# A change to a kernel

A Trainium2 kernel in Tile. Each change is traced through the code before it is run; then its result is given, and at the end why.

## The inputs

From the reference program:

~~~python
kernel_name = 'mk_adj_ffn_d1_adj_256_0109b4'
~~~

The reference program's inputs, by name, type and shape:

~~~text
x: float32 [32, 512, 256]
adj: int32 [512, 512]
L0_gnn_mlp1_w: float32 [256, 512]
L0_gnn_mlp1_b: float32 [512]
L0_gnn_mlp2_w: float32 [512, 256]
L0_gnn_mlp2_b: float32 [256]
L0_gnn_W_fc: float32 [512, 512]
L0_gnn_a_fc: float32 [1024, 1]
L0_gnn_W_hand: float32 [256, 256]
L0_gnn_a_hand: float32 [512, 1]
L0_ffn_W_fx: float32 [256, 512]
L0_ffn_b_fx: float32 [512]
L0_ffn_W_x: float32 [256, 512]
L0_ffn_b_x: float32 [512]
L0_ffn_W_slice: float32 [64, 64]
L0_ffn_b_slice: float32 [64]
L0_ffn_W_q: float32 [64, 64]
L0_ffn_W_k: float32 [64, 64]
L0_ffn_W_v: float32 [64, 64]
L0_ffn_W_out: float32 [512, 256]
L0_ffn_b_out: float32 [256]
L0_ffn_temperature: float32 [1, 8, 1, 1]
~~~

## The kernel

This version passes the check below.

~~~python
from contextlib import ExitStack
import concourse.bass as bass
import concourse.tile as tile
from concourse import mybir
from concourse.masks import make_identity
from concourse._compat import with_exitstack
F32 = mybir.dt.float32
I32 = mybir.dt.int32
AF = mybir.ActivationFunctionType
OP = mybir.AluOpType
AX = mybir.AxisListType
P = 128
ALPHA = 0.2
MASKED = -4.5e16
@with_exitstack
def adj_ffn_kernel(
    ctx: ExitStack,
    tc: tile.TileContext,
    x,
    adj,
    mlp1_w,
    mlp1_b,
    mlp2_w,
    mlp2_b,
    W_fc,
    a_fc,
    W_hand,
    a_hand,
    W_fx,
    b_fx,
    W_x,
    b_x,
    W_slice,
    b_slice,
    W_q,
    W_k,
    W_v,
    W_out,
    b_out,
    temperature,
    out,
):
    nc = tc.nc
    B, N, D = x.shape
    HID = mlp1_w.shape[1]
    NT = N // P
    KD = D // P
    KH = HID // P
    HEADS = temperature.shape[1]
    G = W_slice.shape[1]
    C = W_slice.shape[0]
    INNER = HEADS * C
    NP = INNER // P
    assert G == C == 64 and HEADS * G == 512 and N == 512 and HID == 512 and D == 256
    const = ctx.enter_context(tc.tile_pool(name="const", bufs=1))
    psum = ctx.enter_context(tc.tile_pool(name="psum", bufs=2, space=bass.MemoryType.PSUM))
    def ts(i, n=P):
        return slice(i * n, (i + 1) * n)
    def mm_tile(shape):
        return psum.tile(shape, F32, tag="mm", name="mm", bufs=4)
    def tr_tile(shape):
        return psum.tile(shape, F32, tag="tr", name="tr", bufs=2)
    def sm_tile(shape):
        return psum.tile(shape, F32, tag="sm", name="sm", bufs=2)
    def bcast_dram(ap, n):
        return bass.AP(tensor=ap.tensor, offset=ap.offset, ap=[[0, P], [1, n]])
    xin = ctx.enter_context(tc.tile_pool(name="xin", bufs=3))
    xt = {}
    def load_x(b):
        if b < B:
            xt[b] = xin.tile([P, NT, D], F32, name="xt")
            nc.sync.dma_start(xt[b], x[b].rearrange("(t p) d -> p t d", p=P))
    load_x(0)
    w1 = const.tile([P, KD, HID], F32, name="w1")
    nc.sync.dma_start(w1, mlp1_w.rearrange("(k p) f -> p k f", p=P))
    b1 = const.tile([P, KH], F32, name="b1")
    nc.scalar.dma_start(b1, mlp1_b.rearrange("(m p) -> p m", p=P))
    wfc = const.tile([P, KH, HID], F32, name="wfc")
    nc.scalar.dma_start(wfc, W_fc.rearrange("(k p) f -> p k f", p=P))
    w2 = const.tile([P, KH, D], F32, name="w2")
    nc.sync.dma_start(w2, mlp2_w.rearrange("(k p) f -> p k f", p=P))
    b2 = const.tile([P, KD], F32, name="b2")
    nc.scalar.dma_start(b2, mlp2_b.rearrange("(m p) -> p m", p=P))
    wh = const.tile([P, KD, D], F32, name="wh")
    nc.sync.dma_start(wh, W_hand.rearrange("(k p) f -> p k f", p=P))
    wfx = const.tile([P, KD, INNER], F32, name="wfx")
    nc.scalar.dma_start(wfx, W_fx.rearrange("(k p) f -> p k f", p=P))
    bfx = const.tile([1, INNER], F32, name="bfx")
    nc.scalar.dma_start(bfx, b_fx[None, :])
    bout = const.tile([P, D], F32, name="bout")
    nc.sync.dma_start(bout, bcast_dram(b_out, D))
    ident = const.tile([P, P], F32, name="ident")
    make_identity(nc, ident)
    ones = const.tile([P, 1], F32, name="ones")
    nc.vector.memset(ones, 1.0)
    neg1 = const.tile([P, 1], F32, name="neg1")
    nc.vector.memset(neg1, -1.0)
    mhalf = const.tile([P, NT], F32, name="mhalf")
    nc.vector.memset(mhalf, -0.5)
    def block_diag(name, src):
        t = const.tile([P, P], F32, name=name)
        nc.vector.memset(t, 0.0)
        for s in range(2):
            nc.sync.dma_start(t[ts(s, C), ts(s, C)], src)
        return t
    wq2 = block_diag("wq2", W_q)
    wk2 = block_diag("wk2", W_k)
    tokbd = const.tile([P, NP, P], F32, name="tokbd")
    nc.gpsimd.memset(tokbd, 0.0)
    attbd = const.tile([P, NP, P], F32, name="attbd")
    nc.gpsimd.memset(attbd, 0.0)
    wa1 = const.tile([P, KH, 2], F32, name="wa1")
    wa2 = const.tile([P, KD, 2], F32, name="wa2")
    mbias = const.tile([P, NT, N], F32, name="mbias")
    weff = const.tile([P, KD, INNER], F32, name="weff")
    beff = const.tile([P, INNER], F32, name="beff")
    wvo = const.tile([P, NP, D], F32, name="wvo")
    with tc.tile_pool(name="setup", bufs=1) as sp:
        for w, a, wa, kk, width in ((wfc, a_fc, wa1, KH, HID), (wh, a_hand, wa2, KD, D)):
            ab = sp.tile([P, 2, HID], F32, tag="ab", name="ab", bufs=2)
            nc.sync.dma_start(
                ab[:, :, :width],
                bass.AP(tensor=a.tensor, offset=a.offset, ap=[[0, P], [width, 2], [1, width]]),
            )
            for k in range(kk):
                for s in range(2):
                    scr = sp.tile([P, HID], F32, tag="scr", name="scr", bufs=2)
                    nc.vector.scalar_tensor_tensor(
                        scr[:, :width], w[:, k, :], 1.0, ab[:, s, :width],
                        op0=OP.mult, op1=OP.mult, accum_out=wa[:, k, s : s + 1],
                    )
        adjt = sp.tile([P, NT, N], I32, name="adjt")
        nc.sync.dma_start(adjt, adj.rearrange("(t p) j -> p t j", p=P))
        for t in range(NT):
            nc.vector.tensor_scalar(mbias[:, t, :], adjt[:, t, :], 0.0, None, op0=OP.is_gt)
            nc.vector.tensor_scalar(
                mbias[:, t, :], mbias[:, t, :], -1.0, -MASKED, op0=OP.add, op1=OP.mult
            )
        temp = sp.tile([P, HEADS], F32, name="temp")
        nc.sync.dma_start(temp, bcast_dram(temperature, HEADS))
        nc.vector.tensor_scalar(temp, temp, 0.1, 5.0, op0=OP.max, op1=OP.min)
        rtemp = sp.tile([P, HEADS], F32, name="rtemp")
        nc.vector.reciprocal(rtemp, temp)
        rtemp_b = rtemp[:, :, None].to_broadcast([P, HEADS, G])
        ws2 = sp.tile([P, P], F32, name="ws2")
        nc.vector.memset(ws2, 0.0)
        for s in range(2):
            nc.sync.dma_start(ws2[ts(s, C), ts(s, G)], W_slice)
        wx = sp.tile([P, KD, INNER], F32, name="wx")
        nc.sync.dma_start(wx, W_x.rearrange("(k p) f -> p k f", p=P))
        bxc = sp.tile([P, NP], F32, name="bxc")
        nc.scalar.dma_start(bxc, b_x.rearrange("(m p) -> p m", p=P))
        bsl = sp.tile([P, G], F32, name="bsl")
        nc.scalar.dma_start(bsl, bcast_dram(b_slice, G))
        for k in range(KD):
            pt = tr_tile([P, INNER])
            for p in range(NP):
                nc.tensor.transpose(pt[:, ts(p)], wx[:, k, ts(p)], ident)
            wxT = sp.tile([P, INNER], F32, tag="wxT", name="wxT", bufs=2)
            nc.scalar.copy(wxT, pt)
            pw = mm_tile([P, INNER])
            for p in range(NP):
                nc.tensor.matmul(pw[:, ts(p)], wxT[:, ts(p)], ws2, start=True, stop=True)
            nc.vector.tensor_tensor(
                weff[:, k, :].rearrange("p (h g) -> p h g", g=G),
                pw.rearrange("p (h g) -> p h g", g=G), rtemp_b, op=OP.mult,
            )
        pb = mm_tile([P, INNER])
        for p in range(NP):
            bxb = sp.tile([P, P], F32, tag="bxb", name="bxb", bufs=2)
            nc.vector.tensor_copy(bxb, bxc[:, p : p + 1].to_broadcast([P, P]))
            nc.tensor.matmul(pb[:, ts(p)], bxb, ws2, start=True, stop=True)
        beff3 = beff.rearrange("p (h g) -> p h g", g=G)
        nc.vector.tensor_tensor(
            beff3, pb.rearrange("p (h g) -> p h g", g=G),
            bsl[:, None, :].to_broadcast([P, HEADS, G]), op=OP.add,
        )
        nc.vector.tensor_tensor(beff3, beff3, rtemp_b, op=OP.mult)
        wv2 = sp.tile([P, P], F32, name="wv2")
        nc.vector.memset(wv2, 0.0)
        for s in range(2):
            nc.sync.dma_start(wv2[ts(s, C), ts(s, C)], W_v)
        wo = sp.tile([P, NP, D], F32, name="wo")
        nc.scalar.dma_start(wo, W_out.rearrange("(k p) f -> p k f", p=P))
        pt = tr_tile([P, P])
        nc.tensor.transpose(pt, wv2, ident)
        wv2T = sp.tile([P, P], F32, name="wv2T")
        nc.scalar.copy(wv2T, pt)
        for p in range(NP):
            pv = mm_tile([P, D])
            nc.tensor.matmul(pv, wv2T, wo[:, p, :], start=True, stop=True)
            nc.vector.tensor_copy(wvo[:, p, :], pv)
    work = ctx.enter_context(tc.tile_pool(name="work", bufs=1))
    small = ctx.enter_context(tc.tile_pool(name="small", bufs=3))
    def big(name):
        return work.tile([P, 4, 512], F32, tag="big", name=name, bufs=6)
    def med(name, shape=(P, 4, 256)):
        return work.tile(list(shape), F32, tag="med", name=name, bufs=8)
    def layernorm(src, dst):
        st = small.tile([P, NT, nc.vector.BN_STATS_DIM], F32, name="st")
        mv = small.tile([P, NT, nc.vector.BN_AGGR_DIM], F32, name="mv")
        for t in range(NT):
            nc.vector.bn_stats(st[:, t, :], src[:, t, :])
        for t in range(NT):
            nc.vector.bn_aggr(mv[:, t, :], st[:, t, :])
        rstd = small.tile([P, NT], F32, name="rstd")
        nc.gpsimd.tensor_scalar(rstd, mv[:, :, 1], 1e-5, None, op0=OP.add)
        nc.gpsimd.tensor_tensor(rstd, rstd, mhalf, op=OP.pow)
        for t in range(NT):
            nc.vector.tensor_scalar(
                dst[:, t, :D], src[:, t, :], mv[:, t, 0:1], rstd[:, t : t + 1],
                op0=OP.subtract, op1=OP.mult,
            )
    def transpose_features(src, dst):
        for k in range(KD):
            pt = tr_tile([P, N])
            for t in range(NT):
                nc.tensor.transpose(pt[:, ts(t)], src[:, t, ts(k)], ident)
            if k % 2:
                nc.vector.tensor_copy(dst[:, k, :], pt)
            else:
                nc.scalar.copy(dst[:, k, :], pt)
    def logit_columns(srcT, wa, kk):
        pf = sm_tile([P, NT, 2])
        for t in range(NT):
            for k in range(kk):
                nc.tensor.matmul(
                    pf[:, t, :], srcT[:, k, ts(t)], wa[:, k, :], start=(k == 0), stop=(k == kk - 1)
                )
        f = small.tile([P, NT, 2], F32, name="f")
        nc.vector.tensor_copy(f, pf)
        return f
    def elu_elu(t, m):
        nc.vector.tensor_scalar(m, t, 0.0, None, op0=OP.min)
        nc.scalar.activation(m, m, AF.Exp)
        nc.scalar.activation(m, m, AF.Exp, bias=neg1)
        nc.vector.scalar_tensor_tensor(t, m, -1.0, t, op0=OP.add, op1=OP.max)
    o1Ts = {}
    def front(b):
        load_x(b + 1)
        xn = med("xn")
        layernorm(xt[b], xn)
        yield
        xnT = med("xnT", (P, KD, N))
        transpose_features(xn, xnT)
        yield
        o0T = work.tile([P, KH, N], F32, name="o0T", bufs=1)
        for m in range(KH):
            pm = mm_tile([P, N])
            for k in range(KD):
                nc.tensor.matmul(
                    pm, w1[:, k, ts(m)], xnT[:, k, :], start=(k == 0), stop=(k == KD - 1)
                )
            nc.scalar.activation(o0T[:, m, :], pm, AF.Relu, bias=b1[:, m : m + 1])
            yield
        f = logit_columns(o0T, wa1, KH)
        h = big("h")
        for t in range(NT):
            pm = mm_tile([P, HID])
            for k in range(KH):
                nc.tensor.matmul(
                    pm, o0T[:, k, ts(t)], wfc[:, k, :], start=(k == 0), stop=(k == KH - 1)
                )
            if t % 2:
                nc.vector.tensor_copy(h[:, t, :], pm)
            else:
                nc.scalar.copy(h[:, t, :], pm)
            if t == 0:
                fm = small.tile([P, 1], F32, name="fm")
                nc.vector.tensor_reduce(fm, f[:, :, 1], axis=AX.X, op=OP.max)
            if t == 1:
                pf = sm_tile([P, P])
                nc.tensor.transpose(pf, fm.to_broadcast([P, P]), ident)
                f2m = small.tile([P, 1], F32, name="f2m")
                nc.vector.tensor_reduce(f2m, pf, axis=AX.X, op=OP.max)
                ex = small.tile([P, 4, NT], F32, name="ex")
                beta = 1.0 - ALPHA
                sc = small.tile([P, NT], F32, name="sc")
                nc.vector.tensor_scalar(sc, f[:, :, 0], f2m, None, op0=OP.add)
                nc.vector.tensor_scalar(ex[:, 0], sc, beta, 0.0, op0=OP.mult, op1=OP.min)
                nc.vector.tensor_scalar(ex[:, 1], sc, -beta, 0.0, op0=OP.mult, op1=OP.min)
                nc.vector.tensor_scalar(ex[:, 2], f[:, :, 1], f2m, None, op0=OP.subtract)
                nc.vector.tensor_scalar(
                    ex[:, 3], f[:, :, 1], f2m, ALPHA, op0=OP.subtract, op1=OP.mult
                )
                nc.scalar.activation(ex, ex, AF.Exp)
            if t == 3:
                acb = work.tile([P, 2, N], F32, name="acb", bufs=1)
                for s in range(2):
                    pt = tr_tile([P, N])
                    for i in range(NT):
                        nc.tensor.transpose(
                            pt[:, ts(i)], ex[:, s, i : i + 1].to_broadcast([P, P]), ident
                        )
                    nc.scalar.copy(acb[:, s, :], pt)
            yield
        pT = big("pT")
        for j in range(NT):
            nc.vector.tensor_scalar(
                pT[:, j, :], acb[:, 1, :], ex[:, 3, j : j + 1], None, op0=OP.mult
            )
            nc.vector.scalar_tensor_tensor(
                pT[:, j, :], acb[:, 0, :], ex[:, 2, j : j + 1], pT[:, j, :],
                op0=OP.mult, op1=OP.max,
            )
        yield
        o1T = big("o1T")
        o1Ts[b] = o1T
        pd = sm_tile([P, NT])
        late = []
        def finish(i, u):
            pt = tr_tile([P, KH, P])
            for m in range(KH):
                nc.tensor.transpose(pt[:, m, :], u[:, ts(m)], ident)
            nc.vector.tensor_tensor(o1T[:, :, ts(i)], pt, o0T[:, :, ts(i)], op=OP.add)
        for i in range(NT):
            for j in range(NT):
                nc.tensor.matmul(
                    pd[:, i : i + 1], pT[:, j, ts(i)], ones, start=(j == 0), stop=(j == NT - 1)
                )
        rd = small.tile([P, NT], F32, name="rd")
        nc.vector.reciprocal(rd, pd)
        for i in range(NT):
            pm = mm_tile([P, HID])
            for j in range(NT):
                nc.tensor.matmul(
                    pm, pT[:, j, ts(i)], h[:, j, :], start=(j == 0), stop=(j == NT - 1)
                )
            u = work.tile([P, HID], F32, name="u", bufs=2)
            m = work.tile([P, HID], F32, name="m", bufs=2)
            nc.vector.tensor_scalar(u, pm, rd[:, i : i + 1], None, op0=OP.mult)
            elu_elu(u, m)
            late.append((i, u))
            yield
            if i:
                finish(*late.pop(0))
        yield
        finish(*late.pop(0))
        yield
    def back(b):
        o1T = o1Ts.pop(b)
        o2T = med("o2T", (P, KD, N))
        for m in range(KD):
            pm = mm_tile([P, N])
            for k in range(KH):
                nc.tensor.matmul(
                    pm, w2[:, k, ts(m)], o1T[:, k, :], start=(k == 0), stop=(k == KH - 1)
                )
            nc.scalar.activation(o2T[:, m, :], pm, AF.Relu, bias=b2[:, m : m + 1])
            yield
        f = logit_columns(o2T, wa2, KD)
        h = med("h2")
        for t2 in range(NT // 2):
            pm = mm_tile([P, 2, D])
            for s in range(2):
                for k in range(KD):
                    nc.tensor.matmul(
                        pm[:, s, :], o2T[:, k, ts(2 * t2 + s)], wh[:, k, :],
                        start=(k == 0), stop=(k == KD - 1),
                    )
            nc.vector.tensor_copy(h[:, ts(t2, 2), :], pm)
        f2b = work.tile([P, N], F32, name="f2b", bufs=1)
        pt = tr_tile([P, N])
        for j in range(NT):
            nc.tensor.transpose(pt[:, ts(j)], f[:, j, 1:2].to_broadcast([P, P]), ident)
        nc.scalar.copy(f2b, pt)
        yield
        r2 = med("r2")
        for t2 in range(NT // 2):
            pt = tr_tile([P, 2, D])
            for s in range(2):
                for k in range(KD):
                    nc.tensor.transpose(pt[:, s, ts(k)], o2T[:, k, ts(2 * t2 + s)], ident)
            nc.scalar.copy(r2[:, ts(t2, 2), :], pt)
        yield
        pT = big("p2T")
        den = small.tile([P, NT], F32, name="den")
        nmax = small.tile([P, NT], F32, name="nmax")
        late = []
        def turn(i, e):
            pt = tr_tile([P, NT, P])
            for j in range(NT):
                nc.tensor.transpose(pt[:, j, :], e[:, ts(j)], ident)
            if i % 2:
                nc.vector.tensor_copy(pT[:, :, ts(i)], pt)
            else:
                nc.scalar.copy(pT[:, :, ts(i)], pt)
        for i in range(NT):
            e = work.tile([P, N], F32, name="e", bufs=2)
            nc.vector.scalar_tensor_tensor(
                e, f2b, f[:, i, 0:1], mbias[:, i, :], op0=OP.add, op1=OP.add
            )
            nc.vector.scalar_tensor_tensor(e, e, ALPHA, e, op0=OP.mult, op1=OP.max)
            nc.vector.tensor_reduce(
                nmax[:, i : i + 1], e, axis=AX.X, op=OP.max, negate=True
            )
            nc.scalar.activation(
                e, e, AF.Exp, bias=nmax[:, i : i + 1], accum_out=den[:, i : i + 1]
            )
            late.append((i, e))
            yield
            if i:
                turn(*late.pop(0))
        yield
        turn(*late.pop(0))
        rd = small.tile([P, NT], F32, name="rd2")
        nc.vector.reciprocal(rd, den)
        yield
        x1 = work.tile([P, NT, D], F32, name="x1", bufs=1)
        for i2 in range(NT // 2):
            pm = mm_tile([P, 2, D])
            for s in range(2):
                i = 2 * i2 + s
                for j in range(NT):
                    nc.tensor.matmul(
                        pm[:, s, :], pT[:, j, ts(i)], h[:, j, :], start=(j == 0), stop=(j == NT - 1)
                    )
            u = work.tile([P, 2, D], F32, name="u", bufs=2)
            m = work.tile([P, 2, D], F32, name="m", bufs=2)
            for s in range(2):
                i = 2 * i2 + s
                nc.scalar.activation(u[:, s, :], pm[:, s, :], AF.Copy, scale=rd[:, i : i + 1])
            elu_elu(u, m)
            nc.vector.tensor_tensor(u, u, r2[:, ts(i2, 2), :], op=OP.add)
            nc.vector.scalar_tensor_tensor(
                x1[:, ts(i2, 2), :], u, 0.0, xt[b][:, ts(i2, 2), :], op0=OP.max, op1=OP.add
            )
            yield
        xn = work.tile([P, NT, D + 1], F32, name="xn2", bufs=1)
        nc.gpsimd.memset(xn[:, :, D : D + 1], 1.0)
        layernorm(x1, xn)
        nc.gpsimd.tensor_tensor(
            x1, x1, bout[:, None, :].to_broadcast([P, NT, D]), op=OP.add
        )
        yield
        xnT = med("xn2T", (P, KD, N))
        transpose_features(xn, xnT)
        yield
        w = big("w")
        wT = big("wT")
        late = []
        def turn_w(t):
            pt = tr_tile([P, NP, P])
            for p in range(NP):
                nc.tensor.transpose(pt[:, p, :], w[:, t, ts(p)], ident)
            nc.scalar.copy(wT[:, :, ts(t)], pt)
        for t in range(NT):
            pm = mm_tile([P, INNER])
            for k in range(KD):
                nc.tensor.matmul(
                    pm, xnT[:, k, ts(t)], weff[:, k, :], start=(k == 0), stop=(k == KD - 1)
                )
            wt = w[:, t, :]
            w3 = wt.rearrange("p (h g) -> p h g", g=G)
            nc.vector.tensor_tensor(wt, pm, beff, op=OP.add)
            mx = small.tile([P, HEADS], F32, name="mx")
            nc.vector.tensor_reduce(mx, w3, axis=AX.X, op=OP.max)
            nc.vector.tensor_tensor(
                w3, w3, mx[:, :, None].to_broadcast([P, HEADS, G]), op=OP.subtract
            )
            nc.scalar.activation(wt, wt, AF.Exp)
            rs = small.tile([P, HEADS], F32, name="rs")
            nc.vector.tensor_reduce(rs, w3, axis=AX.X, op=OP.add)
            nc.vector.reciprocal(rs, rs)
            nc.gpsimd.tensor_tensor(
                w3, w3, rs[:, :, None].to_broadcast([P, HEADS, G]), op=OP.mult
            )
            late.append(t)
            yield
            if t:
                turn_w(late.pop(0))
        yield
        turn_w(late.pop(0))
        yield
        s1 = work.tile([P, NP, D + 1], F32, name="s1", bufs=1)
        for p in range(NP):
            pm = mm_tile([P, D + 1])
            for t in range(NT):
                nc.tensor.matmul(
                    pm, w[:, t, ts(p)], xn[:, t, :], start=(t == 0), stop=(t == NT - 1)
                )
            rn = small.tile([P, 1], F32, name="rn")
            nc.vector.tensor_scalar(rn, pm[:, D : D + 1], 1e-5, None, op0=OP.add)
            nc.vector.reciprocal(rn, rn)
            nc.vector.tensor_scalar(s1[:, p, :], pm, rn, None, op0=OP.mult)
            yield
        s1T = med("s1T", (P, KD, INNER))
        for k in range(KD):
            pt = tr_tile([P, INNER])
            for p in range(NP):
                nc.tensor.transpose(pt[:, ts(p)], s1[:, p, ts(k)], ident)
            nc.scalar.copy(s1T[:, k, :], pt)
        pn = sm_tile([1, INNER])
        for p in range(NP):
            nc.tensor.matmul(pn[:, ts(p)], s1[:, p, D : D + 1], ident, start=True, stop=True)
        nrow = work.tile([1, INNER], F32, name="nrow", bufs=1)
        nc.scalar.copy(nrow, pn)
        yield
        pm = mm_tile([P, NP, P])
        for p in range(NP):
            for k in range(KD):
                nc.tensor.matmul(
                    pm[:, p, :], wfx[:, k, ts(p)], s1T[:, k, ts(p)], start=(k == 0), stop=False
                )
            nc.tensor.matmul(
                pm[:, p, :], bfx[:, ts(p)], nrow[:, ts(p)], start=False, stop=True
            )
        for s in range(2):
            nc.vector.tensor_copy(tokbd[ts(s, C), :, ts(s, G)], pm[ts(s, C), :, ts(s, G)])
        yield
        qbd = work.tile([P, NP, P], F32, name="qbd", bufs=1)
        ks = work.tile([P, NP, G], F32, name="ks", bufs=1)
        pq = mm_tile([P, NP, P])
        nc.tensor.matmul(pq, wq2, tokbd, start=True, stop=True)
        nc.scalar.copy(qbd, pq)
        pk = mm_tile([P, NP, P])
        nc.tensor.matmul(pk, wk2, tokbd, start=True, stop=True)
        for s in range(2):
            nc.vector.tensor_copy(ks[ts(s, C), :, :], pk[ts(s, C), :, ts(s, G)])
        yield
        vo = med("vo")
        for p2 in range(NP // 2):
            pv = mm_tile([P, 2, D])
            for s in range(2):
                p = 2 * p2 + s
                nc.tensor.matmul(pv[:, s, :], tokbd[:, p, :], wvo[:, p, :], start=True, stop=True)
            nc.scalar.copy(vo[:, ts(p2, 2), :], pv)
        psc = sm_tile([P, NP, G])
        for p in range(NP):
            nc.tensor.matmul(psc[:, p, :], qbd[:, p, :], ks[:, p, :], start=True, stop=True)
        amax = small.tile([P, NP], F32, name="amax")
        nc.vector.tensor_reduce(amax, psc, axis=AX.X, op=OP.max)
        sc = work.tile([P, NP, G], F32, name="sc", bufs=1)
        nc.vector.tensor_tensor(
            sc, psc, amax[:, :, None].to_broadcast([P, NP, G]), op=OP.subtract
        )
        for s in range(2):
            nc.scalar.activation(
                attbd[ts(s, G), :, ts(s, G)], sc[ts(s, G), :, :], AF.Exp, scale=C ** -0.5
            )
        ra = small.tile([P, NP], F32, name="ra")
        nc.vector.tensor_reduce(ra, attbd, axis=AX.X, op=OP.add)
        nc.vector.reciprocal(ra, ra)
        yield
        pt = tr_tile([P, NP, P])
        for p in range(NP):
            nc.tensor.transpose(pt[:, p, :], attbd[:, p, :], ident)
        attT = work.tile([P, NP, P], F32, name="attT", bufs=1)
        nc.vector.tensor_copy(attT, pt)
        yield
        gg = med("gg")
        for p2 in range(NP // 2):
            pg = mm_tile([P, 2, D])
            for s in range(2):
                p = 2 * p2 + s
                nc.tensor.matmul(pg[:, s, :], attT[:, p, :], vo[:, p, :], start=True, stop=True)
            for s in range(2):
                p = 2 * p2 + s
                nc.scalar.activation(
                    gg[:, p, :], pg[:, s, :], AF.Copy, scale=ra[:, p : p + 1]
                )
        yield
        y = work.tile([P, NT, D], F32, name="y", bufs=2)
        for t2 in range(NT // 2):
            po = mm_tile([P, 2, D])
            for s in range(2):
                t = 2 * t2 + s
                for p in range(NP):
                    nc.tensor.matmul(
                        po[:, s, :], wT[:, p, ts(t)], gg[:, p, :], start=(p == 0), stop=(p == NP - 1)
                    )
            nc.vector.tensor_tensor(y[:, ts(t2, 2), :], po, x1[:, ts(t2, 2), :], op=OP.add)
            yield
        nc.sync.dma_start(out[b].rearrange("(t p) d -> p t d", p=P), y)
    for b in range(B + 1):
        running = []
        if b:
            running.append(back(b - 1))
        if b < B:
            running.append(front(b))
        while running:
            running = [g for g in running if next(g, running) is not running]
_INS = [
    "x",
    "adj",
    "L0_gnn_mlp1_w",
    "L0_gnn_mlp1_b",
    "L0_gnn_mlp2_w",
    "L0_gnn_mlp2_b",
    "L0_gnn_W_fc",
    "L0_gnn_a_fc",
    "L0_gnn_W_hand",
    "L0_gnn_a_hand",
    "L0_ffn_W_fx",
    "L0_ffn_b_fx",
    "L0_ffn_W_x",
    "L0_ffn_b_x",
    "L0_ffn_W_slice",
    "L0_ffn_b_slice",
    "L0_ffn_W_q",
    "L0_ffn_W_k",
    "L0_ffn_W_v",
    "L0_ffn_W_out",
    "L0_ffn_b_out",
    "L0_ffn_temperature",
]
_OUTS = [((32, 512, 256), "float32")]
def kernel(**inputs):
    import numpy as _np
    import concourse.bacc as _bacc
    import concourse.tile as _tile
    from concourse import mybir as _mybir
    from concourse.bass_utils import run_bass_kernel_spmd as _run
    nc = _bacc.Bacc("TRN2", target_bir_lowering=False, num_devices=1)
    arrays, args = {}, []
    for name in _INS:
        a = _np.ascontiguousarray(inputs[name])
        arrays[f"in_{name}_dram"] = a
        args.append(
            nc.dram_tensor(
                f"in_{name}_dram", a.shape, _mybir.dt.from_np(a.dtype), kind="ExternalInput"
            ).ap()
        )
    for i, (shape, dtype) in enumerate(_OUTS):
        dt = _mybir.dt.from_np(_np.dtype(dtype))
        args.append(nc.dram_tensor(f"out_{i}_dram", shape, dt, kind="ExternalOutput").ap())
    with _tile.TileContext(nc) as tc:
        adj_ffn_kernel(tc, *args)
    r = _run(nc, [arrays], core_ids=[0])
    got = tuple(r.results[0][f"out_{i}_dram"] for i in range(len(_OUTS)))
    return got[0]
~~~

## The check

Each version is built for the chip and then run in the instruction-level simulator with its race detector on. The run must end, and the outputs must be finite and agree with the reference within bounds. A version can fail by a data race, a semaphore race, a deadlock, NaN or inf, wrong values, a read of memory that it has not written, or a refusal by the build. The simulator fills memory that was never written with NaN and refuses most reads of bytes that still belong to an earlier tile. Tile gives a tile its slot at its first write; tiles of one tag take their slots in the order in which the code first writes them, while other ready work may be reordered; a deadlock over slots is found when the kernel is built.

## Change 1, to the kernel above

~~~diff
--- before.py
+++ after.py
@@ -57,11 +57,11 @@
     def ts(i, n=P):
         return slice(i * n, (i + 1) * n)
     def mm_tile(shape):
-        return psum.tile(shape, F32, tag="mm", name="mm", bufs=4)
+        return psum.tile(shape, F32, tag="mm", name="mm", bufs=5)
     def tr_tile(shape):
         return psum.tile(shape, F32, tag="tr", name="tr", bufs=2)
     def sm_tile(shape):
-        return psum.tile(shape, F32, tag="sm", name="sm", bufs=2)
+        return psum.tile(shape, F32, tag="sm", name="sm", bufs=1)
     def bcast_dram(ap, n):
         return bass.AP(tensor=ap.tensor, offset=ap.offset, ap=[[0, P], [1, n]])
     xin = ctx.enter_context(tc.tile_pool(name="xin", bufs=3))
@@ -75,18 +75,22 @@
     nc.sync.dma_start(w1, mlp1_w.rearrange("(k p) f -> p k f", p=P))
     b1 = const.tile([P, KH], F32, name="b1")
     nc.scalar.dma_start(b1, mlp1_b.rearrange("(m p) -> p m", p=P))
-    wfc = const.tile([P, KH, HID], F32, name="wfc")
-    nc.scalar.dma_start(wfc, W_fc.rearrange("(k p) f -> p k f", p=P))
+    HH = HID // 2
+    wfc = const.tile([P, KH, 2, HH + 1], F32, name="wfc")
+    for s in range(2):
+        nc.scalar.dma_start(
+            wfc[:, :, s, :HH], W_fc[:, ts(s, HH)].rearrange("(k p) f -> p k f", p=P)
+        )
     w2 = const.tile([P, KH, D], F32, name="w2")
     nc.sync.dma_start(w2, mlp2_w.rearrange("(k p) f -> p k f", p=P))
     b2 = const.tile([P, KD], F32, name="b2")
     nc.scalar.dma_start(b2, mlp2_b.rearrange("(m p) -> p m", p=P))
-    wh = const.tile([P, KD, D], F32, name="wh")
-    nc.sync.dma_start(wh, W_hand.rearrange("(k p) f -> p k f", p=P))
+    wh = const.tile([P, KD, D + 2], F32, name="wh")
+    nc.sync.dma_start(wh[:, :, :D], W_hand.rearrange("(k p) f -> p k f", p=P))
     wfx = const.tile([P, KD, INNER], F32, name="wfx")
     nc.scalar.dma_start(wfx, W_fx.rearrange("(k p) f -> p k f", p=P))
-    bfx = const.tile([1, INNER], F32, name="bfx")
-    nc.scalar.dma_start(bfx, b_fx[None, :])
+    bfx = const.tile([NP, P], F32, name="bfx")
+    nc.scalar.dma_start(bfx, b_fx.rearrange("(p f) -> p f", p=NP))
     bout = const.tile([P, D], F32, name="bout")
     nc.sync.dma_start(bout, bcast_dram(b_out, D))
     ident = const.tile([P, P], F32, name="ident")
@@ -97,37 +101,38 @@
     nc.vector.memset(neg1, -1.0)
     mhalf = const.tile([P, NT], F32, name="mhalf")
     nc.vector.memset(mhalf, -0.5)
-    def block_diag(name, src):
-        t = const.tile([P, P], F32, name=name)
-        nc.vector.memset(t, 0.0)
-        for s in range(2):
-            nc.sync.dma_start(t[ts(s, C), ts(s, C)], src)
-        return t
-    wq2 = block_diag("wq2", W_q)
-    wk2 = block_diag("wk2", W_k)
+    pick = const.tile([NP, NP, P], F32, name="pick")
+    nc.vector.tensor_copy(pick, ident[:NP, :NP, None].to_broadcast([NP, NP, P]))
     tokbd = const.tile([P, NP, P], F32, name="tokbd")
     nc.gpsimd.memset(tokbd, 0.0)
+    qbd = const.tile([P, NP, P], F32, name="qbd")
+    nc.gpsimd.memset(qbd, 0.0)
     attbd = const.tile([P, NP, P], F32, name="attbd")
     nc.gpsimd.memset(attbd, 0.0)
-    wa1 = const.tile([P, KH, 2], F32, name="wa1")
-    wa2 = const.tile([P, KD, 2], F32, name="wa2")
     mbias = const.tile([P, NT, N], F32, name="mbias")
     weff = const.tile([P, KD, INNER], F32, name="weff")
     beff = const.tile([P, INNER], F32, name="beff")
     wvo = const.tile([P, NP, D], F32, name="wvo")
+    wqk = const.tile([P, P], F32, name="wqk")
     with tc.tile_pool(name="setup", bufs=1) as sp:
-        for w, a, wa, kk, width in ((wfc, a_fc, wa1, KH, HID), (wh, a_hand, wa2, KD, D)):
+        for a, width in ((a_fc, HID), (a_hand, D)):
             ab = sp.tile([P, 2, HID], F32, tag="ab", name="ab", bufs=2)
             nc.sync.dma_start(
                 ab[:, :, :width],
                 bass.AP(tensor=a.tensor, offset=a.offset, ap=[[0, P], [width, 2], [1, width]]),
             )
-            for k in range(kk):
+            for k in range(width // P):
                 for s in range(2):
                     scr = sp.tile([P, HID], F32, tag="scr", name="scr", bufs=2)
+                    if width == HID:
+                        w_k, wa = wfc[:, k, :, :HH], wfc[:, k, s, HH : HH + 1]
+                        a_s = ab[:, s, :].rearrange("p (s f) -> p s f", s=2)
+                        scr_k = scr.rearrange("p (s f) -> p s f", s=2)
+                    else:
+                        w_k, wa = wh[:, k, :D], wh[:, k, D + s : D + s + 1]
+                        a_s, scr_k = ab[:, s, :D], scr[:, :D]
                     nc.vector.scalar_tensor_tensor(
-                        scr[:, :width], w[:, k, :], 1.0, ab[:, s, :width],
-                        op0=OP.mult, op1=OP.mult, accum_out=wa[:, k, s : s + 1],
+                        scr_k, w_k, 1.0, a_s, op0=OP.mult, op1=OP.mult, accum_out=wa
                     )
         adjt = sp.tile([P, NT, N], I32, name="adjt")
         nc.sync.dma_start(adjt, adj.rearrange("(t p) j -> p t j", p=P))
@@ -176,24 +181,32 @@
             bsl[:, None, :].to_broadcast([P, HEADS, G]), op=OP.add,
         )
         nc.vector.tensor_tensor(beff3, beff3, rtemp_b, op=OP.mult)
-        wv2 = sp.tile([P, P], F32, name="wv2")
-        nc.vector.memset(wv2, 0.0)
-        for s in range(2):
-            nc.sync.dma_start(wv2[ts(s, C), ts(s, C)], W_v)
+        def twice_transposed(name, src):
+            t = sp.tile([P, P], F32, name=name)
+            nc.vector.memset(t, 0.0)
+            for s in range(2):
+                nc.sync.dma_start(t[ts(s, C), ts(s, C)], src)
+            pt = tr_tile([P, P])
+            nc.tensor.transpose(pt, t, ident)
+            tT = sp.tile([P, P], F32, name=name + "T")
+            nc.scalar.copy(tT, pt)
+            return tT
+        wqT = twice_transposed("wq2", W_q)
+        wkT = twice_transposed("wk2", W_k)
+        pw = mm_tile([P, P])
+        nc.tensor.matmul(pw, wqT, wkT, start=True, stop=True)
+        nc.vector.tensor_copy(wqk, pw)
+        wv2T = twice_transposed("wv2", W_v)
         wo = sp.tile([P, NP, D], F32, name="wo")
         nc.scalar.dma_start(wo, W_out.rearrange("(k p) f -> p k f", p=P))
-        pt = tr_tile([P, P])
-        nc.tensor.transpose(pt, wv2, ident)
-        wv2T = sp.tile([P, P], F32, name="wv2T")
-        nc.scalar.copy(wv2T, pt)
         for p in range(NP):
             pv = mm_tile([P, D])
             nc.tensor.matmul(pv, wv2T, wo[:, p, :], start=True, stop=True)
             nc.vector.tensor_copy(wvo[:, p, :], pv)
     work = ctx.enter_context(tc.tile_pool(name="work", bufs=1))
     small = ctx.enter_context(tc.tile_pool(name="small", bufs=3))
-    def big(name):
-        return work.tile([P, 4, 512], F32, tag="big", name=name, bufs=6)
+    def big(name, shape=(P, 4, 512)):
+        return work.tile(list(shape), F32, tag="big", name=name, bufs=6)
     def med(name, shape=(P, 4, 256)):
         return work.tile(list(shape), F32, tag="med", name=name, bufs=8)
     def layernorm(src, dst):
@@ -220,21 +233,14 @@
                 nc.vector.tensor_copy(dst[:, k, :], pt)
             else:
                 nc.scalar.copy(dst[:, k, :], pt)
-    def logit_columns(srcT, wa, kk):
-        pf = sm_tile([P, NT, 2])
-        for t in range(NT):
-            for k in range(kk):
-                nc.tensor.matmul(
-                    pf[:, t, :], srcT[:, k, ts(t)], wa[:, k, :], start=(k == 0), stop=(k == kk - 1)
-                )
-        f = small.tile([P, NT, 2], F32, name="f")
-        nc.vector.tensor_copy(f, pf)
-        return f
-    def elu_elu(t, m):
-        nc.vector.tensor_scalar(m, t, 0.0, None, op0=OP.min)
+    def elu_elu(parts, m, u):
+        (v0, rd0, cols0), (v1, rd1, cols1) = parts
+        nc.vector.tensor_scalar(u[:, cols0], v0, rd0, None, op0=OP.mult)
+        nc.scalar.activation(u[:, cols1], v1, AF.Copy, scale=rd1)
+        nc.vector.tensor_scalar(m, u, 0.0, None, op0=OP.min)
         nc.scalar.activation(m, m, AF.Exp)
         nc.scalar.activation(m, m, AF.Exp, bias=neg1)
-        nc.vector.scalar_tensor_tensor(t, m, -1.0, t, op0=OP.add, op1=OP.max)
+        nc.vector.scalar_tensor_tensor(u, m, -1.0, u, op0=OP.add, op1=OP.max)
     o1Ts = {}
     def front(b):
         load_x(b + 1)
@@ -253,47 +259,46 @@
                 )
             nc.scalar.activation(o0T[:, m, :], pm, AF.Relu, bias=b1[:, m : m + 1])
             yield
-        f = logit_columns(o0T, wa1, KH)
-        h = big("h")
+        h = big("h", (P, NT, 2, HH + 1))
         for t in range(NT):
-            pm = mm_tile([P, HID])
-            for k in range(KH):
-                nc.tensor.matmul(
-                    pm, o0T[:, k, ts(t)], wfc[:, k, :], start=(k == 0), stop=(k == KH - 1)
-                )
-            if t % 2:
-                nc.vector.tensor_copy(h[:, t, :], pm)
-            else:
-                nc.scalar.copy(h[:, t, :], pm)
-            if t == 0:
-                fm = small.tile([P, 1], F32, name="fm")
-                nc.vector.tensor_reduce(fm, f[:, :, 1], axis=AX.X, op=OP.max)
-            if t == 1:
-                pf = sm_tile([P, P])
-                nc.tensor.transpose(pf, fm.to_broadcast([P, P]), ident)
-                f2m = small.tile([P, 1], F32, name="f2m")
-                nc.vector.tensor_reduce(f2m, pf, axis=AX.X, op=OP.max)
-                ex = small.tile([P, 4, NT], F32, name="ex")
-                beta = 1.0 - ALPHA
-                sc = small.tile([P, NT], F32, name="sc")
-                nc.vector.tensor_scalar(sc, f[:, :, 0], f2m, None, op0=OP.add)
-                nc.vector.tensor_scalar(ex[:, 0], sc, beta, 0.0, op0=OP.mult, op1=OP.min)
-                nc.vector.tensor_scalar(ex[:, 1], sc, -beta, 0.0, op0=OP.mult, op1=OP.min)
-                nc.vector.tensor_scalar(ex[:, 2], f[:, :, 1], f2m, None, op0=OP.subtract)
-                nc.vector.tensor_scalar(
-                    ex[:, 3], f[:, :, 1], f2m, ALPHA, op0=OP.subtract, op1=OP.mult
-                )
-                nc.scalar.activation(ex, ex, AF.Exp)
-            if t == 3:
-                acb = work.tile([P, 2, N], F32, name="acb", bufs=1)
-                for s in range(2):
-                    pt = tr_tile([P, N])
-                    for i in range(NT):
-                        nc.tensor.transpose(
-                            pt[:, ts(i)], ex[:, s, i : i + 1].to_broadcast([P, P]), ident
-                        )
-                    nc.scalar.copy(acb[:, s, :], pt)
-            yield
+            for s in range(2):
+                pm = mm_tile([P, HH + 1])
+                for k in range(KH):
+                    nc.tensor.matmul(
+                        pm, o0T[:, k, ts(t)], wfc[:, k, s, :], start=(k == 0), stop=(k == KH - 1)
+                    )
+                if s:
+                    nc.vector.tensor_copy(h[:, t, s, :], pm)
+                else:
+                    nc.scalar.copy(h[:, t, s, :], pm)
+            yield
+        f1, f2 = h[:, :, 0, HH], h[:, :, 1, HH]
+        fm = small.tile([P, 1], F32, name="fm")
+        nc.vector.tensor_reduce(fm, f2, axis=AX.X, op=OP.max)
+        pf = sm_tile([P, P])
+        nc.tensor.transpose(pf, fm.to_broadcast([P, P]), ident)
+        f2m = small.tile([P, 1], F32, name="f2m")
+        nc.vector.tensor_reduce(f2m, pf, axis=AX.X, op=OP.max)
+        ex = small.tile([P, 4, NT], F32, name="ex")
+        beta = 1.0 - ALPHA
+        sc = small.tile([P, NT], F32, name="sc")
+        nc.vector.tensor_scalar(sc, f1, f2m, None, op0=OP.add)
+        nc.vector.tensor_scalar(ex[:, 0], sc, beta, 0.0, op0=OP.mult, op1=OP.min)
+        nc.vector.tensor_scalar(ex[:, 1], sc, -beta, 0.0, op0=OP.mult, op1=OP.min)
+        nc.vector.tensor_scalar(ex[:, 2], f2, f2m, None, op0=OP.subtract)
+        nc.vector.tensor_scalar(ex[:, 3], f2, f2m, ALPHA, op0=OP.subtract, op1=OP.mult)
+        nc.scalar.activation(ex, ex, AF.Exp)
+        yield
+        nc.vector.memset(f1, 1.0)
+        acb = work.tile([P, 2, N], F32, name="acb", bufs=1)
+        for s in range(2):
+            pt = tr_tile([P, N])
+            for i in range(NT):
+                nc.tensor.transpose(
+                    pt[:, ts(i)], ex[:, s, i : i + 1].to_broadcast([P, P]), ident
+                )
+            nc.scalar.copy(acb[:, s, :], pt)
+        yield
         pT = big("pT")
         for j in range(NT):
             nc.vector.tensor_scalar(
@@ -306,7 +311,6 @@
         yield
         o1T = big("o1T")
         o1Ts[b] = o1T
-        pd = sm_tile([P, NT])
         late = []
         def finish(i, u):
             pt = tr_tile([P, KH, P])
@@ -314,22 +318,18 @@
                 nc.tensor.transpose(pt[:, m, :], u[:, ts(m)], ident)
             nc.vector.tensor_tensor(o1T[:, :, ts(i)], pt, o0T[:, :, ts(i)], op=OP.add)
         for i in range(NT):
-            for j in range(NT):
-                nc.tensor.matmul(
-                    pd[:, i : i + 1], pT[:, j, ts(i)], ones, start=(j == 0), stop=(j == NT - 1)
-                )
-        rd = small.tile([P, NT], F32, name="rd")
-        nc.vector.reciprocal(rd, pd)
-        for i in range(NT):
-            pm = mm_tile([P, HID])
-            for j in range(NT):
-                nc.tensor.matmul(
-                    pm, pT[:, j, ts(i)], h[:, j, :], start=(j == 0), stop=(j == NT - 1)
-                )
-            u = work.tile([P, HID], F32, name="u", bufs=2)
-            m = work.tile([P, HID], F32, name="m", bufs=2)
-            nc.vector.tensor_scalar(u, pm, rd[:, i : i + 1], None, op0=OP.mult)
-            elu_elu(u, m)
+            pms = [mm_tile([P, HH + 1]), mm_tile([P, HH])]
+            for s, pm in enumerate(pms):
+                for j in range(NT):
+                    nc.tensor.matmul(
+                        pm, pT[:, j, ts(i)], h[:, j, s, : HH + 1 - s],
+                        start=(j == 0), stop=(j == NT - 1),
+                    )
+            rd = small.tile([P, 1], F32, name="rd")
+            nc.vector.reciprocal(rd, pms[0][:, HH : HH + 1])
+            u = work.tile([P, HID], F32, tag="u", name="u", bufs=2)
+            m = work.tile([P, HID], F32, tag="m", name="m", bufs=2)
+            elu_elu([(pm[:, :HH], rd, ts(s, HH)) for s, pm in enumerate(pms)], m, u)
             late.append((i, u))
             yield
             if i:
@@ -348,21 +348,21 @@
                 )
             nc.scalar.activation(o2T[:, m, :], pm, AF.Relu, bias=b2[:, m : m + 1])
             yield
-        f = logit_columns(o2T, wa2, KD)
-        h = med("h2")
-        for t2 in range(NT // 2):
-            pm = mm_tile([P, 2, D])
-            for s in range(2):
-                for k in range(KD):
-                    nc.tensor.matmul(
-                        pm[:, s, :], o2T[:, k, ts(2 * t2 + s)], wh[:, k, :],
-                        start=(k == 0), stop=(k == KD - 1),
-                    )
-            nc.vector.tensor_copy(h[:, ts(t2, 2), :], pm)
+        h = work.tile([P, NT, D + 2], F32, name="h2", bufs=1)
+        for t in range(NT):
+            pm = mm_tile([P, D + 2])
+            for k in range(KD):
+                nc.tensor.matmul(
+                    pm, o2T[:, k, ts(t)], wh[:, k, :], start=(k == 0), stop=(k == KD - 1)
+                )
+            if t % 2:
+                nc.vector.tensor_copy(h[:, t, :], pm)
+            else:
+                nc.scalar.copy(h[:, t, :], pm)
         f2b = work.tile([P, N], F32, name="f2b", bufs=1)
         pt = tr_tile([P, N])
         for j in range(NT):
-            nc.tensor.transpose(pt[:, ts(j)], f[:, j, 1:2].to_broadcast([P, P]), ident)
+            nc.tensor.transpose(pt[:, ts(j)], h[:, j, D + 1 : D + 2].to_broadcast([P, P]), ident)
         nc.scalar.copy(f2b, pt)
         yield
         r2 = med("r2")
@@ -388,7 +388,7 @@
         for i in range(NT):
             e = work.tile([P, N], F32, name="e", bufs=2)
             nc.vector.scalar_tensor_tensor(
-                e, f2b, f[:, i, 0:1], mbias[:, i, :], op0=OP.add, op1=OP.add
+                e, f2b, h[:, i, D : D + 1], mbias[:, i, :], op0=OP.add, op1=OP.add
             )
             nc.vector.scalar_tensor_tensor(e, e, ALPHA, e, op0=OP.mult, op1=OP.max)
             nc.vector.tensor_reduce(
@@ -413,14 +413,13 @@
                 i = 2 * i2 + s
                 for j in range(NT):
                     nc.tensor.matmul(
-                        pm[:, s, :], pT[:, j, ts(i)], h[:, j, :], start=(j == 0), stop=(j == NT - 1)
+                        pm[:, s, :], pT[:, j, ts(i)], h[:, j, :D], start=(j == 0), stop=(j == NT - 1)
                     )
-            u = work.tile([P, 2, D], F32, name="u", bufs=2)
-            m = work.tile([P, 2, D], F32, name="m", bufs=2)
-            for s in range(2):
-                i = 2 * i2 + s
-                nc.scalar.activation(u[:, s, :], pm[:, s, :], AF.Copy, scale=rd[:, i : i + 1])
-            elu_elu(u, m)
+            u = work.tile([P, 2, D], F32, tag="u", name="u", bufs=2)
+            m = work.tile([P, 2, D], F32, tag="m", name="m", bufs=2)
+            elu_elu(
+                [(pm[:, s, :], rd[:, 2 * i2 + s : 2 * i2 + s + 1], s) for s in range(2)], m, u
+            )
             nc.vector.tensor_tensor(u, u, r2[:, ts(i2, 2), :], op=OP.add)
             nc.vector.scalar_tensor_tensor(
                 x1[:, ts(i2, 2), :], u, 0.0, xt[b][:, ts(i2, 2), :], op0=OP.max, op1=OP.add
@@ -490,33 +489,32 @@
             for p in range(NP):
                 nc.tensor.transpose(pt[:, ts(p)], s1[:, p, ts(k)], ident)
             nc.scalar.copy(s1T[:, k, :], pt)
-        pn = sm_tile([1, INNER])
-        for p in range(NP):
-            nc.tensor.matmul(pn[:, ts(p)], s1[:, p, D : D + 1], ident, start=True, stop=True)
-        nrow = work.tile([1, INNER], F32, name="nrow", bufs=1)
-        nc.scalar.copy(nrow, pn)
+        pn = sm_tile([NP, P])
+        nc.tensor.transpose(pn, s1[:, :, D], ident)
+        nrow = work.tile([NP, NP, P], F32, name="nrow", bufs=1)
+        nc.vector.tensor_tensor(
+            nrow, pick, pn[:, None, :].to_broadcast([NP, NP, P]), op=OP.mult
+        )
         yield
         pm = mm_tile([P, NP, P])
         for p in range(NP):
             for k in range(KD):
                 nc.tensor.matmul(
-                    pm[:, p, :], wfx[:, k, ts(p)], s1T[:, k, ts(p)], start=(k == 0), stop=False
-                )
-            nc.tensor.matmul(
-                pm[:, p, :], bfx[:, ts(p)], nrow[:, ts(p)], start=False, stop=True
-            )
+                    pm[:, p, :], wfx[:, k, ts(p)], s1T[:, k, ts(p)],
+                    start=(p == 0 and k == 0), stop=False,
+                )
+        nc.tensor.matmul(pm, bfx, nrow, start=False, stop=True)
+        def diagonal(dst, src):
+            nc.vector.tensor_copy(dst(0), src(0))
+            nc.scalar.copy(dst(1), src(1))
+        tok = work.tile([P, NP, G], F32, name="tok", bufs=1)
+        diagonal(lambda s: tok[ts(s, C), :, :], lambda s: pm[ts(s, C), :, ts(s, G)])
         for s in range(2):
-            nc.vector.tensor_copy(tokbd[ts(s, C), :, ts(s, G)], pm[ts(s, C), :, ts(s, G)])
-        yield
-        qbd = work.tile([P, NP, P], F32, name="qbd", bufs=1)
-        ks = work.tile([P, NP, G], F32, name="ks", bufs=1)
-        pq = mm_tile([P, NP, P])
-        nc.tensor.matmul(pq, wq2, tokbd, start=True, stop=True)
-        nc.scalar.copy(qbd, pq)
-        pk = mm_tile([P, NP, P])
-        nc.tensor.matmul(pk, wk2, tokbd, start=True, stop=True)
-        for s in range(2):
-            nc.vector.tensor_copy(ks[ts(s, C), :, :], pk[ts(s, C), :, ts(s, G)])
+            nc.gpsimd.tensor_copy(tokbd[ts(s, C), :, ts(s, G)], tok[ts(s, C), :, :])
+        yield
+        pq = mm_tile([P, NP, G])
+        nc.tensor.matmul(pq, wqk, tok, start=True, stop=True)
+        diagonal(lambda s: qbd[ts(s, C), :, ts(s, G)], lambda s: pq[ts(s, C), :, :])
         yield
         vo = med("vo")
         for p2 in range(NP // 2):
@@ -527,7 +525,7 @@
             nc.scalar.copy(vo[:, ts(p2, 2), :], pv)
         psc = sm_tile([P, NP, G])
         for p in range(NP):
-            nc.tensor.matmul(psc[:, p, :], qbd[:, p, :], ks[:, p, :], start=True, stop=True)
+            nc.tensor.matmul(psc[:, p, :], qbd[:, p, :], tok[:, p, :], start=True, stop=True)
         amax = small.tile([P, NP], F32, name="amax")
         nc.vector.tensor_reduce(amax, psc, axis=AX.X, op=OP.max)
         sc = work.tile([P, NP, G], F32, name="sc", bufs=1)
~~~

### Trace

1. The diff, in order.
   - PSUM tags: `mm` 4 to 5, `sm` 2 to 1, `tr` stays at 2.
   - `wfc` becomes `[P, KH, 2, 257]` and `wh` `[P, KD, 258]`; `wa1` and `wa2` move into their spare columns. `bfx` becomes `[4, 128]`.
   - `wq2`/`wk2` leave const; `pick`, `qbd` and `wqk` enter it.
   - Setup: the accum loop gets strided views, and `twice_transposed` serves W_q, W_k and W_v.
   - `big` takes a shape, `logit_columns` goes, and `elu_elu` takes two parts.
   - Front: `h` carries logit columns, `memset(f1, 1.0)` replaces the `pd` matmuls, and each row block uses two `mm` tiles.
   - Back: `h2` becomes a work tile of width 258; `pn`/`nrow` are rebuilt; one `start` serves the token bank; `tok` replaces `ks`; `pq` uses `wqk`.

2. PSUM space: 5 + 2 + 1 = 8 banks, exactly the 8 there are. The widest new tiles, `[P, 258]` and `[P, 257]`, take 1032 and 1028 bytes, each inside a 2048-byte bank.

3. SBUF bytes per partition.
   - Const: 4096 + 8224 + 4096 + 2064 + 4096 + 512 + 1024 + 512 + 4×2048 + 8192 + 4096 + 2048 + 4096 + 512 plus tiny ones, about 51920.
   - `xin`: 12288.
   - Work: big 6×8224 = 49344, med 32768, o0T 8192, acb 4096, u and m 8192, h2 4128, f2b 2048, e 4096, x1 4096, xn2 4112, s1 4112, nrow 2048, tok 1024, sc 1024, attT 2048, y 8192; total 139520.
   - Small: about 1.8 KB.
   - The sum is near 205600 against about 212,800 usable (about 208 KiB), so about 7 KB is left. The setup pool is closed before `work` opens and is far smaller.

4. Are the extra columns written before use? For `a_fc`, k = 0..3 and s = 0,1, with `accum_out=wfc[:, k, s, HH : HH + 1]`: all eight are written. Input `wfc[:, k, :, :HH]` skips column 256, so the accumulator lands outside what is read. `a_s` splits the 512 values into halves 0..255 and 256..511, as `wfc` does. For `a_hand`, k = 0,1 writes columns 256 and 257. The accumulator is one value per partition, summed over both free dims. No column stays NaN.

5. Front `h`: at t=0, s=0 the matmul over four k gives h columns 0..255 and f1; s=1 gives 256..511 and f2. t=3 is the same. `f1, f2 = h[:, :, 0, HH], h[:, :, 1, HH]` are `[P, 4]` views with a step of 514. Does `nc.vector.memset(f1, 1.0)` destroy a needed value? f1's only reader is `sc`, written earlier in code; Tile tracks the write after read. f2 is not touched. The attention matmul with s=0 reads 257 columns, so `pms[0][:, 256]` is the sum of pT over j, the old `pd`. With s=1 the slice is `: HH + 1 - s` = 256 columns. It matches.

6. `elu_elu` in front reads `pms[0]` on Vector and `pms[1]` on Scalar, separate banks. In back both parts are in one `pm` bank. Can Vector and Scalar collide there? The Trainium skill's PSUM page says even two reads by different engines on one bank and quadrant collide. Here both reads are of one Tile tensor, and Tile's bank tracker serialises two engines in the same bank of a tensor. `u[:, 0]` and `u[:, 1]` are `[P, D]`, disjoint, and both are written before `m` reads `u`. Closed.

7. Slots: could one `sm` slot deadlock? `pf` is written and then reduced; `pn` is written and then multiplied; `psc` is written, reduced and subtracted. None needs a later `sm` tile before its last reader. `pms` holds two `mm` tiles of five, both finished by `elu_elu`. `big`: o1T of the previous batch ends at back's second trip, while front's `h` begins at its seventh; after that h, pT, o1T, p2T, w and wT make six at most. `med` loses a tile. No cycle arises.

8. Layer two: `h[:, i, D : D + 1]` is f1 and `h[:, j, D + 1 : D + 2]` is f2; the final matmul takes `:D`. The indices agree with step 4.

9. Bias: `transpose(pn, s1[:, :, D], ident)` takes `[128, 4]` to `[4, 128]`. `pick[q,p,:]` is 1 where q = p, copied from `ident[:4, :4]`. So `nrow[q,p,f]` is the norm of p where q = p and 0 elsewhere. `matmul(pm, bfx, nrow)` gives bfx[p,m]·norm[p,f] over 512 columns with K = 4, equal to the old product. The multiply has one PSUM input.

10. Accumulation: `start=(p == 0 and k == 0)`. The skill's PSUM page says a first flag clears the bits of the whole bank on the written quadrants, and a matmul without it overwrites where the bit is clear. At p=0,k=0 the bank is cleared and columns 0..127 are set; k=1 adds. At p=1,k=0 the bits are clear, so it overwrites; k=1 adds. p=3 behaves alike. The bias matmul then adds everywhere. Could p=1,k=0 run first? It reads the same `s1T[:, 0, :]` as p=0,k=0, which is written by one copy, so it is ready no earlier, and both write one bank of one Tile tensor, where Tile keeps two TensorE instructions in queue order. The bias matmul overlaps every region and stays after all of them.

11. `diagonal`: Vector copies `pm[0:64, :, 0:64]` and Scalar `pm[64:128, :, 64:128]`, different quadrants. Both halves of `tok` are written. GpSimd then copies SBUF to SBUF into `tokbd`, whose off-diagonal zeros come from the const memset. `qbd` is also zeroed once, and only its diagonal blocks are rewritten. GpSimd touches no PSUM.

12. Algebra: `wqk` = (wqT).T @ wkT = Wq Wkᵀ. `pq` = wqkᵀ tok = Wk Wqᵀ tok. `psc` = qbdᵀ tok = tokᵀ Wq Wkᵀ tok, which equals the old qᵀk. The blocks stay with their head because `wqk` is block diagonal. The transposition direction is right.

13. `twice_transposed` names its tiles wq2, wq2T, wk2, wk2T, wv2 and wv2T. Do they share a one-buffer tag through variable `t`? The removed `block_diag` used the same form, and its two tiles both had to stay live in a `bufs=1` pool to the end of the run; that could only build if names give separate tags. wqT and wkT therefore coexist.

14. No fault survived. The riskiest new access is the single-start token bank, closed by `start=(p == 0 and k == 0)` with the zero-region rule; next is the shared bank in back's `elu_elu`, closed by Tile's bank tracking. The forecast is that the version passes.

Verdict before the run: it passes the check (chance of passing: 88 in 100).

### Result

The version passed the check. It also gave the right result on a Trainium2 chip.

## Why change 1 passed

A near version produced NaN or inf:

~~~text
NonfiniteError: dt.float32@m_704_set:[[512, 128], [1, 512]]_acted has 237 nonfinite elements, 0.36163330078125%
~~~

From that version to this one:

~~~diff
--- before.py
+++ after.py
@@ -235,12 +235,11 @@
                 nc.scalar.copy(dst[:, k, :], pt)
     def elu_elu(parts, m, u):
-        for v, rd, cols in parts:
-            nc.scalar.activation(m[:, cols], v, AF.Exp, scale=rd)
+        (v0, rd0, cols0), (v1, rd1, cols1) = parts
+        nc.vector.tensor_scalar(u[:, cols0], v0, rd0, None, op0=OP.mult)
+        nc.scalar.activation(u[:, cols1], v1, AF.Copy, scale=rd1)
+        nc.vector.tensor_scalar(m, u, 0.0, None, op0=OP.min)
+        nc.scalar.activation(m, m, AF.Exp)
         nc.scalar.activation(m, m, AF.Exp, bias=neg1)
-        nc.vector.tensor_scalar(m, m, 1.0, -1.0, op0=OP.min, op1=OP.add)
-        for v, rd, cols in parts:
-            nc.vector.scalar_tensor_tensor(
-                u[:, cols], v, rd, m[:, cols], op0=OP.mult, op1=OP.max
-            )
+        nc.vector.scalar_tensor_tensor(u, m, -1.0, u, op0=OP.add, op1=OP.max)
     o1Ts = {}
     def front(b):
~~~

The easiest place to break was the double exponential in `elu_elu`. The code evaluates `exp(exp(v) - 1)`, which stays at or below 1 only for v ≤ 0 and overflows fp32 for v above about 4.5. Here `nc.vector.tensor_scalar(m, u, 0.0, None, op0=OP.min)` comes before either `AF.Exp`. The inner exponential is then at most 1 and the outer one at most exp(0) = 1. The final `max` of `m - 1` and `u` gives the positive branch from `u`.

The near version took `activation(m[:, cols], v, AF.Exp, scale=rd)` with no clamp and applied `OP.min` only after the second exponential. Its message names `m`, `acted`, with 237 nonfinite of 128 × 512 = 65536 elements, 0.3616 %. The pattern is 512 wide, while the first near exponential writes halves. The failing instruction is therefore likely the second one, `activation(m, m, AF.Exp, bias=neg1)`. It overflows fp32 once the scaled value passes about 4.5, because exp(4.5) - 1 is about 89. The later `min` with 1.0 would have made such infinities finite again, but the check rejects inf on the way.

The other real risk is the token bank. `start=(p == 0 and k == 0)` clears it once, and the skill's PSUM page says later matmuls overwrite where the bit is clear, so the closing `matmul(pm, bfx, nrow, ...)` adds to every block.

The trace in hindsight. The forecast was right. Steps 5, 9, 10 and 12 carry the algebra and the accumulation. The trace never asked about overflow: step 6 treats `elu_elu` only for bank sharing and write order, and omits the clamp that the near run shows to be decisive. One step rests on inference: step 13 infers tags from the removed `block_diag`. The pass settles that the build accepts the names, slots and space, and that the results hold.

To carry over. When a change rewrites nested exponentials, check that the clamp stands before the first one, since a clamp after the last still lets inf appear on the way, which this check rejects.
